# A change to a kernel

A Trainium2 kernel in raw Bass. Each change is traced through the code before it is run; then its result is given, and at the end why.

## The inputs

The reference program's inputs, by name, type and shape:

~~~text
x: float32 [3125, 128]
src: int32 [50000]
dst: int32 [50000]
edge_weight: float32 [50000]
L0_gnn_W: float32 [128, 128]
L0_gnn_a: float32 [256, 1]
L1_gnn_W: float32 [3, 128, 128]
L1_gnn_b: float32 [3, 128]
L2_gnn_W: float32 [5, 256, 256]
L2_gnn_w_ih: float32 [768, 256]
L2_gnn_w_hh: float32 [768, 256]
L2_gnn_b_ih: float32 [768]
L2_gnn_b_hh: float32 [768]
L2_gnn_l0_w: float32 [256, 384]
L2_gnn_l0_b: float32 [256]
L2_gnn_l1_w: float32 [128, 256]
L2_gnn_l1_b: float32 [128]
L3_gnn_W1: float32 [128, 128]
L3_gnn_b1: float32 [128]
L3_gnn_W2: float32 [128, 128]
L3_gnn_b2: float32 [128]
~~~

## The kernel

This version passes the check below. Parts that the changes do not touch are left out, as marked.

~~~python
import concourse.bass as bass
from concourse import mybir
from concourse.alu_op_type import AluOpType as ALU
from contextlib import ExitStack
N, D, E = 3125, 128, 50000
P = 125
T = N // P
CH = 500
NQ = CH // P
NC = N // CH
SC = NC + 1
LANE = 128
ET = -(-E // LANE)
EG = 4
WIN = 512 // T
NW = -(-N // WIN)
# ... lines 17 to 20 left out
GL, CL = 5, 3
# ... lines 22 to 27 left out
STEP = 4
PAD_SRC, PAD_DST = N + 1, -2
BATCH = 5
NBATCH = 2 * -(-ET // (2 * BATCH))
MERGE = (NW - 1) // STEP
assert (NW - 1) % STEP == 0 and NBATCH == 2 * MERGE + 2 and NBATCH * BATCH <= EG * LANE
ZF = MERGE
# ... lines 35 to 45 left out
def gnn_kernel(nc, x, src, dst, ew, aW, aA, cW, cB, gW, wih, whh, bih, bhh, l0w, l0b, l1w, l1b,
# ... lines 47 to 53 left out
    scatD = dram("scatD", (NBATCH, LANE, 2 * BATCH), i32)
# ... lines 55 to 68 left out
    with ctx:
        def sem(name):
            return ctx.enter_context(nc.semaphore(name))
# ... lines 72 to 75 left out
        with ExitStack() as c:
            def sb(name, shape, dt=f32):
                return c.enter_context(nc.sbuf_tensor(name, shape, dt))
            ecol = sb("ecol", [128, 4, EG * LANE])
            edges = dict(
# ... lines 81 to 83 left out
                keyc=ecol[:, 2],
# ... lines 85 to 92 left out
            prepare(nc, sem, PS, big, edges, x, src, dst, ew, aW, aA, gW, wih, whh, l0w, l1w, w1, w2,
                    keyD, csD, VD, whhD, l0D, l1D, w12D, xhD)
            counts(nc, sem, PS, banks, A, edges, keyD, scatD, WT, colD, rowD)
        layers(nc, sem, PS, big, A, x, aW, cW, cB, bih, bhh, l0b, l1b, b1, b2, out, WT, scatD, VD, whhD, l0D, l1D, w12D,
# ... lines 97 to 99 left out
    def sb(name, shape, dt=f32):
        size, at = 1, used[0]
        for n in shape[1:]:
            size *= n
        used[0] += -(-size // (2 if dt == f16 else 1))
        assert used[0] <= T * N // 2, name
        v = big[0:shape[0], at:used[0]]
        if dt != f32:
            v = v.bitcast(dt)
        dims = " ".join(f"d{i}" for i in range(1, len(shape)))
        kw = {f"d{i}": shape[i] for i in range(2, len(shape))}
        return v[:, 0:size].rearrange(f"p ({dims}) -> p {dims}", **kw) if len(shape) > 2 else v[:, 0:size]
# ... lines 112 to 117 left out
def prepare(nc, sem, PS, big, edges, x, src, dst, ew, aW, aA, gW, wih, whh, l0w, l1w, w1, w2,
            keyD, csD, VD, whhD, l0D, l1D, w12D, xhD):
    with ExitStack() as c:
        sb = pieces(big)
# ... lines 122 to 167 left out
        loaded, eloaded, padded, made, chain = (sem(s) for s in ("loaded", "eloaded", "padded", "made", "chain"))
        edge_t, edge_c, w_t, w_c, v_t, v_c, v_st = (
            sem(s) for s in ("edge_t", "edge_c", "w_t", "w_c", "v_t", "v_c", "v_st"))
        x_in, u_t, root_r, red_r, outs, cs_out, gathered, gath_t, gath_c = (
            sem(s) for s in ("x_in", "u_t", "root_r", "red_r", "outs", "cs_out", "gathered", "gath_t", "gath_c"))
        dve_did = sem("dve_did")
        ABC, EDGES, CS, CAND, ROWS, LESS, VAR, PAIR = range(1, 9)
        def runs(nat, rows, cols, tr, per=4):
# ... lines 176 to 187 left out
        with nc.Block() as block:
            @block.gpsimd
            def _(pool):
# ... lines 191 to 209 left out
                pool.wait_ge(dve_did, CAND)
                nc.gpsimd.partition_all_reduce(red[:].rearrange("p a w -> p (a w)"), cand[:].rearrange("p a w -> p (a w)"), 128,
                                               bass.bass_isa.ReduceOp.max).then_inc(red_r, 1)
                pool.wait_ge(dve_did, ROWS)
# ... lines 214 to 219 left out
            def _(sp):
# ... lines 221 to 228 left out
                sp.wait_ge(dve_did, EDGES)
                sp.dma_start(keyD.rearrange("(g t) e -> t g e", g=EG), key[:]).then_inc(outs, 16)
                sp.wait_ge(dve_did, CS)
                sp.dma_start(csD.rearrange("(g t) e -> t g e", g=EG), cs[:].rearrange("t g a e -> t g (a e)")).then_inc(cs_out, 16)
                sp.wait_ge(dve_did, PAIR)
                sp.dma_start(xhD, pair[:]).then_inc(outs, 16)
                sp.wait_ge(w_c, len(jobs))
                for d_, s_ in ((whhD, whhT), (l0D, l0T), (l1D, l1T), (w12D, w12T)):
                    sp.dma_start(d_, s_[:].rearrange("p a b -> p (a b)")).then_inc(outs, 16)
                sp.wait_ge(outs, 16 * 6)
            @block.tensor
            def _(pe):
# ... lines 241 to 254 left out
                pe.wait_ge(dve_did, ABC)
# ... lines 256 to 259 left out
                pe.wait_ge(dve_did, EDGES)
                pe.wait_ge(dve_did, CS)
# ... lines 262 to 279 left out
                pe.wait_ge(dve_did, LESS)
# ... lines 281 to 289 left out
            def _(act):
# ... lines 291 to 300 left out
                for i, (nat, tr, b, a, m) in enumerate(jobs):
                    act.wait_ge(w_t, i + 1)
                    nc.scalar.copy(tr[:, b, a * 128:(a + m) * 128], PS[i % 6][:, 0:m * 128]).then_inc(w_c, 1)
                act.wait_ge(dve_did, VAR)
                act.wait_ge(made, 1)
                nc.scalar.activation(st[:, 1, :], st[:, 0, :], ACT.Sqrt, bias=eps[0:P, :], scale=1.0 / D).then_inc(root_r, 1)
                for i in range(4 * GL):
# ... lines 308 to 311 left out
                    nc.scalar.copy(V[:, l % 2, (j // 2) * GATES + (j % 2) * HALF:(j // 2) * GATES + (j % 2 + 1) * HALF],
# ... lines 313 to 320 left out
            def _(dve):
                n = [0]
                def done(ins):
                    n[0] += 1
                    ins.then_inc(chain, 1)
                    dve.wait_ge(chain, n[0])
                V_ = nc.vector
                dve.wait_ge(loaded, 16 * 9)
                last = V_.tensor_copy(abc[:], acol[:, :, None].to_broadcast([128, 2, P]))
                last.then_inc(dve_did, 1)
                dve.wait_ge(eloaded, 16 * edge_dmas)
                done(V_.tensor_copy(ef[:], ei[:]))
                V_.scalar_tensor_tensor(key[:], ef[:, 0], float(N), ef[:, 1], ALU.mult, ALU.add).then_inc(dve_did, 1)
                dve.wait_ge(dve_did, EDGES)
# ... lines 335 to 338 left out
                V_.scalar_tensor_tensor(cs[:, :, 1, :], part[:], -float(P), ef[:, 0], ALU.mult, ALU.add).then_inc(dve_did, 1)
# ... lines 340 to 355 left out
                V_.tensor_scalar(cand[:, 0, :], cand[:, 0, :], -1.0, None, ALU.mult).then_inc(dve_did, 1)
# ... lines 357 to 359 left out
                done(V_.tensor_scalar(start[:, 0:NW], red[:, 0, :], -1.0, FAR, ALU.mult, ALU.add))
                done(V_.tensor_scalar(start[:, 0:NW], start[:, 0:NW], float(ET - 1), None, ALU.min))
                done(V_.tensor_scalar(hit[:], near4[:], 0.0, None, ALU.is_ge))
                done(V_.scalar_tensor_tensor(hit[:], near4[:], 3.0, hit[:], ALU.is_le, ALU.mult))
                done(V_.tensor_tensor(near4[:], near4[:], hit[:], ALU.mult))
                done(V_.tensor_reduce(place[:], near4[:], X, ALU.add))
                done(V_.tensor_tensor(picked[:], start[:].rearrange("p (b j) -> p b j", j=32),
                                      hit[:, None, :].to_broadcast([128, SB, 32]), ALU.mult))
                done(V_.tensor_reduce(tile[:], picked[:], X, ALU.add))
                done(V_.tensor_scalar(tile[:], tile[:], place[:], None, ALU.add))
                V_.tensor_copy(tilei[:], tile[:]).then_inc(dve_did, 1)
                done(V_.tensor_scalar(place[:], place[:], -float(WC // 4), None, ALU.mult))
                done(V_.tensor_scalar(woff[:], woff[:], place[:], None, ALU.add))
                done(V_.tensor_scalar(vis[:, 0, :], start[0:1, 0:NW], float(SPAN), None, ALU.add))
                done(V_.tensor_tensor(vis[:, 1, :], red[0:1, 1, :], vis[:, 0, :], ALU.subtract))
                done(V_.scalar_tensor_tensor(vis[:, 2, :], vis[:, 1, :], 0.0, wno[:], ALU.is_gt, ALU.mult))
                done(V_.tensor_reduce(top[:], vis[:, 2, 0:NW - 1], X, ALU.max))
                done(V_.tensor_scalar(top[:], top[:], 1.0, None, ALU.max))
                done(V_.tensor_scalar(vis[:, 2, :], wno[:], top[:], None, ALU.is_le))
                done(V_.memset(vis[:, 2, NW - 1:NW], 1.0))
                done(V_.scalar_tensor_tensor(vis[:, 2, :], vis[:, 1, :], 1.0, vis[:, 2, :], ALU.max, ALU.mult))
                done(V_.tensor_tensor_scan(vis[:, 3, :], vis[:, 2, :], nil[:], 0.0, ALU.add, ALU.add))
                done(V_.tensor_tensor(vis[:, 4, :], vis[:, 3, :], vis[:, 2, :], ALU.subtract))
                done(V_.scalar_tensor_tensor(vis[:, 5, :], vis[:, 0, :], RAISE, vis[:, 4, :], ALU.add, ALU.subtract))
                V_.tensor_copy(visits[:, 0, 0:NW], vis[:, 4, :])
                V_.tensor_copy(visits[:, 1, 0:NW], vis[:, 3, :])
                V_.tensor_copy(visits[:, 3, 0:1], top[:])
                done(V_.tensor_copy(visits[:, 2, 0:NW], vis[:, 5, :]))
                for g in range(EG):
                    dve.wait_ge(edge_t, g + 1)
                    V_.tensor_copy(ecol[:, :, g * LANE:(g + 1) * LANE], PS[6][:].rearrange("p (a t) -> p a t", a=4)).then_inc(edge_c, 1)
                dve.wait_ge(edge_c, EG)
                w = ecol[:, 3]
                V_.tensor_copy(wp[:, :, 3], rank[:].bitcast(f32).to_broadcast([128, EG * LANE]))
                left = [a[:].rearrange("p g e -> p (g e)") for a in (near, part)]
                for q in range(3):
                    done(V_.tensor_copy(wp[:, :, q], w))
                    if q < 2:
                        done(V_.tensor_tensor(left[q], w, wp[:, :, q], ALU.subtract))
                        w = left[q]
                dve.wait_ge(gathered, 16 * SB)
                V_.tensor_tensor(gath[:, :, 0, :], gath[:, :, 0, :], woff[:, :, None].to_broadcast([128, SB, LANE]), ALU.subtract).then_inc(dve_did, 1)
                dve.wait_ge(x_in, 16)
                bc = lambda a: a[:, :, None].to_broadcast([P, T, D])
                done(V_.tensor_reduce(st[:, 2, :], xn[:], X, ALU.add))
                done(V_.tensor_scalar(st[:, 3, :], st[:, 2, :], 1.0 / D, None, ALU.mult))
                done(V_.tensor_tensor(xn[:], xn[:], bc(st[:, 3, :]), ALU.subtract))
                done(V_.tensor_tensor(sq[:], xn[:], xn[:], ALU.mult))
                V_.tensor_reduce(st[:, 0, :], sq[:], X, ALU.add).then_inc(dve_did, 1)
                dve.wait_ge(root_r, 1)
                done(V_.reciprocal(st[:, 2, :], st[:, 1, :]))
                done(V_.tensor_scalar(st[:, 0, :], st[:, 0, :], 1.0 / D, EPS, ALU.mult, ALU.add))
                newton(V_, done, st[:, 2, :], st[:, 0, :], st[:, 1, :])
                done(V_.tensor_tensor(xn[:], xn[:], bc(st[:, 2, :]), ALU.mult))
                done(V_.tensor_scalar(sq[:], xn[:], 0.0, None, ALU.max))
                done(V_.tensor_scalar(xn[:], sq[:], UP, None, ALU.mult))
                done(V_.tensor_copy(pair[:, :, 0, :], xn[:]))
                V_.tensor_tensor(pair[:, :, 1, :], xn[:], pair[:, :, 0, :], ALU.subtract).then_inc(dve_did, 1)
                dve.wait_ge(dve_did, PAIR)
                dve.wait_ge(u_t, 1)
                done(V_.tensor_copy(uT[:].rearrange("p h d -> p (h d)"), PS[0][0:P, 0:256]))
                for h, to in enumerate((scol, tcol)):
                    done(V_.tensor_tensor(xn[:], sq[:], uT[:, h:h + 1, :].to_broadcast([P, T, D]), ALU.mult))
                    done(V_.tensor_reduce(to[:], xn[:], X, ALU.add))
                for b in range(SB):
                    dve.wait_ge(gath_t, b + 1)
                    V_.tensor_copy(wcol[:, :, b * LANE:(b + 1) * LANE],
                                   PS[6 + b % 2][:, 0:256].rearrange("p (a r) -> p a r", a=2)).then_inc(gath_c, 1)
def counts(nc, sem, PS, banks, A, edges, keyD, scatD, WT, colD, rowD):
    with ExitStack() as c:
        def sb(name, shape, dt=f32):
            return c.enter_context(nc.sbuf_tensor(name, shape, dt))
        comb, sib, keyc, wc, wp, rank, wcol, visits, tcol, scol, ident = (
            edges[n] for n in ("comb", "sib", "keyc", "wc", "wp", "rank", "wcol", "visits", "tcol", "scol", "ident"))
        pairs = sb("pairs", [128, WC], f16)
        nodes = sb("nodes", [128, P], f16)
        first = sb("first", [128, NW])
        OHP = SPAN * WC
        wide = sb("wide", [128, OHP + 2 * BATCH * LANE])
        ohp = wide[:, 0:OHP].bitcast(f16).rearrange("p (h s n) -> p h s n", h=2, s=SPAN)
# ... lines 440 to 449 stand in the diff
        far = sb("far", [128, 1])
        nzb = sb("nz", [128, SC, CH], f16)
        nz = nzb[0:P]
        zero = nzb[:].rearrange("p b n -> p (b n)").bitcast(f32)[:, 0:ZN].rearrange("p (o z) -> p o z", o=1)
        col = sb("col", [P, 4, T])
        root = sb("root", [P, 3, T])
        top = sb("top", [P, 3, T])
# ... lines 457 to 473 stand in the diff
        def windows(eng, window, merge=None, ahead=0):
            for b in range(ahead):
                merge(0, b)
            with eng.Fori(0, MERGE) as i:
                for j in range(STEP):
                    window(i * STEP + j, WIN, j)
                    if merge and j % 2:
                        b = j // 2 + ahead
                        merge(i + b // 2, b % 2)
            window(NW - 1, LAST, 0)
            if merge:
                for h in range(ahead, 2):
                    merge(MERGE, h)
        def rest(eng, window):
            end = eng.value_load(visits[0:1, 3, 0:1], min_val=1, max_val=NW - 1)
            with eng.Fori(0, end) as w:
                window(w, WIN)
            window(NW - 1, LAST)
        def span(eng, w):
            at = bass.ds(w, 1)
            return (eng.value_load(visits[0:1, 0, at], min_val=0, max_val=(ET + 3) * NW),
                    eng.value_load(visits[0:1, 1, at], min_val=1, max_val=(ET + 3) * NW))
        with nc.Block() as block:
            @block.gpsimd
            def _(pool):
                g = nc.gpsimd
                g.iota(pairs[:], [[1, WC]], base=0, channel_multiplier=0, allow_small_or_imprecise_dtypes=True).then_inc(set_, 1)
# ... lines 501 to 507 stand in the diff
                g.memset(identh[:], 0.0).then_inc(set_, 1)
                pool.wait_ge(set_, NSET)
# ... lines 510 to 520 stand in the diff
                    for h in range(2):
                        keys(2 * i + h, h)
                    sp.dma_start(WT[bass.ds(i * (LANE * ZW), LANE * ZW), :].rearrange("(p a w) o -> p a (w o)", p=LANE, w=ZN),
                                 zero.to_broadcast([128, ZW // ZN, ZN])).then_inc(zeros, 16)
                for h in range(2):
                    keys(2 * MERGE + h, h)
                sp.wait_ge(dve_did, SCAT)
                sp.dma_start(scatD.rearrange("b p c -> p b c"), scat.rearrange("p b k q -> p b (k q)")).then_inc(outs, 16)
                sp.wait_ge(dve_did, COLS)
                sp.dma_start(colD, col[:].rearrange("p a t -> p (a t)")).then_inc(outs, 16)
                sp.wait_ge(dve_did, ROWS)
                sp.dma_start(rowD.rearrange("h (k p) -> k h p", p=P), srows[:]).then_inc(outs, 16)
                sp.wait_ge(outs, 48)
                sp.wait_ge(zeros, 16 * ZF)
            @block.vector
            def _(dve):
                V_ = nc.vector
                dve.wait_ge(set_, NSET + 1)
                def window(w, n, j):
                    dve.wait_ge(win_r, w + 1)
                    V_.tensor_tensor(ohs[:, j % 2], nodes[:, None, :].to_broadcast([128, SPAN, P]),
                                     wcol[:, 1, bass.ds(w * SPAN, SPAN)][:, :, None].to_broadcast([128, SPAN, P]), ALU.is_equal)
                    for k in range(SPAN):
                        last = V_.tensor_scalar(ohp[:, j % 2, k], pairs[:], wcol[:, 0, bass.ds(w * SPAN + k, 1)], None, ALU.is_equal)
                    last.then_inc(oh_made, 1)
                windows(dve, window)
                dve.wait_ge(win_out, NW + 4)
                dve.wait_ge(win_r, NW + 2)
                def more(w, n):
                    v0, v1 = span(dve, w)
                    off = dve.value_load(visits[0:1, 2, bass.ds(w, 1)], min_val=0, max_val=ET + SPAN + int(RAISE))
                    with dve.Fori(v0, v1) as v:
                        t = nc.s_assert_within(v + off - int(RAISE), 0, EG * LANE - 1, skip_runtime_bounds_check_because=
                                               "the table of visits keeps to the edge tiles")
                        V_.tensor_scalar(ohs[:, 0, 0], nodes[:], sib[:, bass.ds(t, 1)], None, ALU.is_equal)
                        V_.tensor_scalar(ohp[:, 0, 0], pairs[:], first[:, bass.ds(w, 1)], comb[:, bass.ds(t, 1)],
                                         ALU.subtract, ALU.is_equal).then_inc(x_made, 1)
                        dve.wait_ge(x_prod, v + 1)
                        dve.sem_inc(tick, 1)
                        part = A[:, :, bass.ds(w * WIN, n)]
                        V_.tensor_tensor(part, part, PS[0][0:P, 0:n * T].rearrange("p (n a) -> p a n", a=T), ALU.add).then_inc(x_added, 1)
                        dve.wait_ge(x_added, v + 1)
                rest(dve, more)
                n = [0]
                def done(ins):
                    n[0] += 1
                    ins.then_inc(chain, 1)
                    dve.wait_ge(chain, n[0])
                nt = NBATCH * BATCH
                dve.wait_ge(eq_used, NBATCH + 2)
                bq = lambda a: a.rearrange("p (b q) -> p b q", q=BATCH)
                V_.tensor_reduce(scat[:, :, 1, :].bitcast(f32), sums[:, 0:nt, 0:3].rearrange("p (b q) k -> p b q k", q=BATCH),
                                 X, ALU.add).then_inc(dve_did, 1)
                done(V_.tensor_scalar(thr[:], rank[:].bitcast(f32), 2.5, None, ALU.mult))
                done(V_.tensor_scalar(wc[:, 0:nt], keyc[:, 0:nt], dump[:], -1.0, ALU.subtract, ALU.mult))
                done(V_.scalar_tensor_tensor(wc[:, 0:nt], sums[:, 0:nt, 3], thr[:], wc[:, 0:nt], ALU.is_gt, ALU.mult))
                V_.tensor_tensor(scat[:, :, 0, :], bq(wc[:, 0:nt]), bq(keyc[:, 0:nt]), ALU.add).then_inc(dve_did, 1)
                dve.wait_ge(dve_did, SCAT)
                V_.memset(acc, 1e30).then_inc(acc_r, SC)
                with dve.Fori(0, T) as j:
                    for b in range(SC):
                        part = acc[:, b * CH:b * CH + W[b]]
                        dve.wait_ge(nz_r, SC * j + b + 1 + SC)
                        dve.wait_ge(acc_r, SC * j + b + 1)
                        V_.scalar_tensor_tensor(part, nz[:, b, 0:W[b]], tcol[:, bass.ds(j, 1)], part, ALU.subtract, ALU.min).then_inc(acc_r, 1)
                for b in range(SC):
                    dve.wait_ge(pe_did, 1 + b + 1)
                    k = W[b] // P
                    V_.tensor_reduce(top[:, 0, b * NQ:b * NQ + k], PS[b][0:P, 0:W[b]].rearrange("p (k q) -> p k q", k=k), X, ALU.min).then_inc(acc_x, 1)
                dve.wait_ge(acc_x, SC)
                done(V_.tensor_tensor(top[:, 1, :], scol[:], top[:, 0, :], ALU.subtract))
                done(V_.scalar_tensor_tensor(top[:, 2, :], top[:, 1, :], ALPHA, top[:, 1, :], ALU.mult, ALU.max))
                V_.tensor_tensor(top[:, 0, :], scol[:], top[:, 2, :], ALU.subtract)
                done(V_.scalar_tensor_tensor(top[:, 1, :], scol[:], ALPHA, top[:, 2, :], ALU.mult, ALU.subtract))
                V_.tensor_copy(col[:, 0, :], tcol[:]).then_inc(dve_did, 1)
                V_.tensor_scalar(col[:, 1, :], tcol[:], ALPHA, None, ALU.mult)
                dve.wait_ge(pe_did, DEG_T)
                done(V_.tensor_scalar(root[:, 0, :], PS[7][0:P, 0:T], 1.0, None, ALU.add))
                V_.tensor_copy(root[:, 1, :], root[:, 0, :]).then_inc(dve_did, 1)
                dve.wait_ge(root_r, 1)
                done(V_.reciprocal(root[:, 2, :], root[:, 1, :]))
                newton(V_, done, root[:, 2, :], root[:, 0, :], root[:, 1, :])
                V_.tensor_scalar(col[:, 3, :], root[:, 2, :], UP, None, ALU.mult)
                V_.tensor_copy(col[:, 2, :], root[:, 2, :]).then_inc(dve_did, 1)
                dve.wait_ge(pe_did, ROWS_T)
                V_.tensor_copy(srows[:], PS[0][0:T, 0:256].rearrange("p (h c) -> p h c", h=2)[:, :, 0:P]).then_inc(dve_did, 1)
            @block.scalar
            def _(act):
# ... lines 609 to 631 stand in the diff
                        act.wait_ge(tp_r, SC * j + b + 1)
                        act.wait_ge(acc_r, SC * j + b + 1)
                        nc.scalar.activation(nz[:, b, 0:W[b]], PS[b][0:P, 0:W[b]], ACT.Relu, scale=-BIG, bias=far[0:P, :]).then_inc(nz_r, 1)
                act.wait_ge(dve_did, DEGREES)
                nc.scalar.activation(root[:, 1, :], root[:, 1, :], ACT.Sqrt).then_inc(root_r, 1)
            @block.tensor
            def _(pe):
                pe.sem_inc(win_r, 2)
                pe.sem_inc(eq_used, 2)
                pe.wait_ge(set_, NSET + 1)
                def window(w, n, j):
                    pe.wait_ge(win_out, w + 1)
                    pe.wait_ge(oh_made, w + 1)
                    for k in range(SPAN):
                        last = nc.tensor.matmul(PS[j][0:P, 0:WC], ohs[:, j % 2, k], ohp[:, j % 2, k], start=(k == 0), stop=(k == SPAN - 1))
# ... lines 647 to 653 stand in the diff
                                                start=True, stop=True)
                    last.then_inc(eq_used, 1)
                windows(pe, window, merge)
                def more(w, n):
                    v0, v1 = span(pe, w)
                    with pe.Fori(v0, v1) as v:
                        pe.wait_ge(x_made, v + 1)
                        nc.tensor.matmul(PS[0][0:P, 0:WC], ohs[:, 0, 0], ohp[:, 0, 0], start=True, stop=True).then_inc(x_prod, 1)
                rest(pe, more)
                pe.wait_ge(dve_did, SCAT)
                with pe.Fori(0, T) as j:
                    for b in range(SC):
                        pe.wait_ge(nz_r, SC * j + b + 1)
                        for q in range(W[b] // P):
                            a = b * NQ + q
                            tile = A[:, a, bass.ds(j * P, P)]
                            nc.tensor.matmul(PS[7][0:P, bass.ds(j, 1)], tile, oneh[:], start=(a == 0), stop=(a == T - 1))
                            last = nc.tensor.matmul(PS[b][0:P, q * P:(q + 1) * P], tile, identh[0:P, 0:P], start=True, stop=True)
                        last.then_inc(tp_r, 1)
                pe.sem_inc(pe_did, 1)
                pe.wait_ge(acc_r, SC * T + SC)
                for b in range(SC):
                    for k in range(W[b] // P):
                        last = nc.tensor.transpose(PS[b][0:P, k * P:(k + 1) * P], acc[:, b * CH + k * P:b * CH + (k + 1) * P], ident[0:P, 0:P])
                    last.then_inc(pe_did, 1)
                pe.wait_ge(dve_did, TOPS)
                for h in range(2):
                    last = nc.tensor.transpose(PS[0][0:T, h * 128:h * 128 + P], top[:, h, :], ident[0:P, 0:P])
                last.then_inc(pe_did, 1)
class Done:
    def __init__(self, eng, sem):
        self.eng, self.sem, self.n = eng, sem, 0
    def __call__(self, ins, start=None):
        self.n += 1
        ins.then_inc(self.sem, 1)
        self.eng.wait_ge(self.sem, self.n if start is None else start + self.n)
def scatter(nc, pool, sems, scat, scatD, WT, first, end):
    got, added, landed = sems
    with pool.Fori(first, end) as b:
        pool.dma_start(scat[:], scatD[bass.ds(b, 1)].rearrange("o p c -> (o p) c")).then_inc(got, 16)
        pool.wait_ge(got, 16 * b + 16)
        pool.sem_inc(landed, 1)
        for q in range(BATCH):
            nc.gpsimd.indirect_dma_start(out=WT, out_offset=bass.IndirectOffsetOnAxis(ap=scat[:, q:q + 1], axis=0),
                                         in_=scat[:, BATCH + q:BATCH + q + 1].bitcast(f32), in_offset=None,
                                         compute_op=ALU.add).then_inc(added, 16)
            pool.wait_ge(added, 16 * (BATCH * b + q + 1))
            pool.sem_inc(landed, 1)
def layers(nc, sem, PS, big, A, x, aW, cW, cB, bih, bhh, l0b, l1b, b1, b2, out, WT, scatD, VD, whhD, l0D, l1D, w12D,
           rowD, xhD, xh1D, x1D, x2D, colD, hnD, hTD, xhTD):
    with ExitStack() as c:
        def sb(name, shape, dt=f32):
            return c.enter_context(nc.sbuf_tensor(name, shape, dt))
        ident = sb("identf", [128, 128])
        identh = sb("identh", [128, 128], f16)
        col = sb("cols", [P, 4, T])
        scat = sb("scatp", [128, 2 * BATCH], i32)
        scat_sems = [sem("scat_" + n) for n in ("got", "added", "landed")]
        attention(nc, sem, PS, x, aW, rowD, xhD, xh1D, x1D, colD, A, ident, identh, col, scat, scat_sems, scatD, WT)
        convolutions(nc, sem, PS, cW, cB, scat, scat_sems, scatD, WT, xh1D, x1D, x2D, hnD, hTD, xhTD, A, ident, identh, col)
        gru(nc, sem, PS, bih, bhh, scat, scat_sems, scatD, WT, VD, whhD, hnD, hTD, A, ident)
    tail(nc, sem, PS, big, l0b, l1b, b1, b2, out, WT, l0D, l1D, w12D, x2D, hTD, xhTD)
def norm(V_, done, mid, y, xc, sq, st, relu_to):
    q = y.shape[1]
    bc = lambda a: a[:, :, None].to_broadcast([P, q, D])
    done(V_.tensor_reduce(st[:, 0, :], y, X, ALU.add))
    done(V_.tensor_scalar(st[:, 1, :], st[:, 0, :], 1.0 / D, None, ALU.mult))
    done(V_.tensor_tensor(xc, y, bc(st[:, 1, :]), ALU.subtract))
    done(V_.tensor_tensor(sq, xc, xc, ALU.mult))
    done(V_.tensor_reduce(st[:, 0, :], sq, X, ALU.add))
    mid(V_.tensor_scalar(st[:, 2, :], st[:, 0, :], 1.0 / D, EPS, ALU.mult, ALU.add))
    done(V_.reciprocal(st[:, 0, :], st[:, 3, :]))
    newton(V_, done, st[:, 0, :], st[:, 2, :], st[:, 3, :])
    if relu_to is None:
        done(V_.tensor_tensor(xc, xc, bc(st[:, 0, :]), ALU.mult))
    else:
        done(V_.tensor_tensor(xc, xc, bc(st[:, 0, :]), ALU.mult))
        done(V_.tensor_scalar(relu_to, xc, 0.0, None, ALU.max))
def attention(nc, sem, PS, x, aW, rowD, xhD, xh1D, x1D, colD, A, ident, identh, col, scat, scat_sems, scatD, WT):
    with ExitStack() as c:
        def sb(name, shape, dt=f32):
            return c.enter_context(nc.sbuf_tensor(name, shape, dt))
# ... lines 736 to 748 left out
        names = ("made", "loaded", "sr_in", "sr_free", "a_r", "z_r", "e_r", "p_r", "ph_r", "pl_r", "cell_r", "tr_r",
                 "sum_r", "hT_r", "out_r", "exp_r", "var_r", "root_r", "x_in", "x_out", "y_r", "chain", "sum_free")
        (made, loaded, sr_in, sr_free, a_r, z_r, e_r, p_r, ph_r, pl_r, cell_r, tr_r,
         sum_r, hT_r, out_r, exp_r, var_r, root_r, x_in, x_out, y_r, chain, sum_free) = (sem("a0_" + n) for n in names)
        xt = x.rearrange("(k p) d -> p k d", p=P)
        def chunks(eng, body):
            with eng.Fori(0, NC) as ch:
                body(ch, CH)
            body(NC, P)
        def cells(eng, ch, stages, lag):
# ... lines 759 to 765 left out
            with eng.Fori(1, T // UN) as g:
# ... lines 767 to 772 left out
        with nc.Block() as block:
            @block.sync
            def _(sp):
# ... lines 776 to 778 left out
                def body(ch, w):
                    k = w // P
                    sp.wait_ge(sr_free, 2 * ch + 2)
                    sp.dma_start(sr[:, :, 0:w], rowD[:, bass.ds(ch * CH, w)].rearrange("(o h) n -> o h n", o=1).to_broadcast([P, 2, w])).then_inc(sr_in, 16)
# ... lines 783 to 789 left out
                sp.sem_inc(x_in, 16)
                sp.sem_inc(x_out, 32)
# ... lines 792 to 804 left out
            def _(act):
                act.wait_ge(loaded, 48)
                def body(ch, w):
                    k = w // P
                    act.wait_ge(sr_in, 16 * ch + 16)
                    def lift(m, j, i, g):
                        act.wait_ge(pl_r, m + 1)
                        nc.scalar.activation(z[:, i, 0:w], sr[:, 1, 0:w], ACT.Identity, bias=col[:, 1, bass.ds(j, 1)]).then_inc(a_r, 1)
# ... lines 813 to 815 left out
                    def high(m, j, i, g):
                        act.wait_ge(p_r, m + 1 + 2 * UN)
                        act.wait_ge(cell_r, m - 1 + 2 * UN)
                        nc.scalar.copy(ph[:, i % 3, 0, 0:w], z[:, i, 0:w]).then_inc(ph_r, 1)
                    cells(act, ch, [lift, expo, high], 2)
                    act.sem_inc(sr_free, 1)
# ... lines 822 to 827 left out
            def _(pe):
                pe.wait_ge(made, 5)
                pe.wait_ge(loaded, 48)
                pe.sem_inc(cell_r, 2 * UN)
# ... lines 832 to 862 left out
            def _(dve):
                V_ = nc.vector
                dve.wait_ge(loaded, 48)
                dve.sem_inc(sr_free, 2)
                dve.sem_inc(p_r, 2 * UN)
                dve.sem_inc(sum_free, 1)
                dve.sem_inc(pl_r, UN)
                def body(ch, w):
# ... lines 871 to 883 left out
                    dve.sem_inc(sr_free, 1)
# ... lines 885 to 887 left out
                    def dn(ins):
                        done.n += 1
                        ins.then_inc(chain, 1)
                        dve.wait_ge(chain, ch * K_ + done.n - n0)
# ... lines 892 to 895 left out
                    dve.sem_inc(sum_free, 1)
# ... lines 897 to 903 left out
                    dve.sem_inc(y_r, 1)
# ... lines 905 to 908 left out
                    dve.sem_inc(y_r, 1)
                    dve.wait_ge(x_out, 32 * ch + 64)
                    assert done.n - n0 == K_, done.n - n0
                done = Done(dve, chain)
                chunks(dve, body)
def convolutions(nc, sem, PS, cW, cB, scat, scat_sems, scatD, WT, xh1D, x1D, x2D, hnD, hTD, xhTD, A, ident, identh, col):
    with ExitStack() as c:
        def sb(name, shape, dt=f32):
            return c.enter_context(nc.sbuf_tensor(name, shape, dt))
# ... lines 918 to 925 left out
        bias = sb("cBs", [P, CL, D])
# ... lines 927 to 932 left out
        names = ("loaded", "g_r", "agg_r", "aT_r", "o_r", "var_r", "root_r", "chain", "y_free", "x1_in", "x2_r",
                 "x2_out", "pair_r", "pair_out", "tr_r", "hs_r", "hs_out0", "hs_out1", "zset", "z_out", "var2", "root2", "chain2")
        (loaded, g_r, agg_r, aT_r, o_r, var_r, root_r, chain, y_free, x1_in, x2_r,
         x2_out, pair_r, pair_out, tr_r, hs_r, hs_out0, hs_out1, zset, z_out, var2, root2, chain2) = (sem("c_" + n) for n in names)
        hs_out = (hs_out0, hs_out1)
        def steps(eng, body):
            with eng.Fori(0, CL - 1) as l:
                with eng.Fori(0, NC) as ch:
                    body(l, ch, CH, l * SC + ch)
                body(l, NC, P, l * SC + NC)
        def last(eng, body, after):
            body(0, CH)
            with eng.Fori(0, NC // 2 - 1) as c:
# ... lines 946 to 953 left out
        with nc.Block() as block:
# ... lines 955 to 959 left out
            def _(sp):
                sp.dma_start(xr[:], xh1D).then_inc(loaded, 16)
                sp.dma_start(W[:], cW.rearrange("l p d -> p l d")).then_inc(loaded, 16)
                sp.dma_start(bias[:], cB.rearrange("(o l) d -> o l d", o=1).to_broadcast([P, CL, D])).then_inc(loaded, 16)
                sp.wait_ge(zset, 1)
                sp.dma_start(hTD[:, 1, :].rearrange("p (t n) -> p t n", n=P), zt[:].to_broadcast([128, T, P])).then_inc(z_out, 16)
                sp.wait_ge(agg_r, (CL - 1) * SC)
                sp.dma_start(x2, x1D).then_inc(x1_in, 16)
                for s_, n in ((hs_out0, 32), (hs_out1, 32)):
                    sp.sem_inc(s_, n)
# ... lines 970 to 984 left out
            def _(pe):
                pe.wait_ge(loaded, 48)
                pe.sem_inc(o_r, 1)
# ... lines 988 to 1009 left out
                pe.sem_inc(tr_r, 1)
# ... lines 1011 to 1018 left out
            def _(act):
                def step(l, ch, w, s):
# ... lines 1021 to 1023 left out
                    nc.scalar.activation(aT[:, 0:w], PS[0][:, 0:w], ACT.Copy, scale=1.0 / UP).then_inc(aT_r, 1)
# ... lines 1025 to 1027 left out
                act.sem_inc(hs_r, 2)
# ... lines 1029 to 1032 left out
                def after(ch, w, par, c):
                    act.wait_ge(tr_r, ch + 2)
                    act.wait_ge(hs_out[par], 32 * c + 32)
                    nc.scalar.copy(hs[:, par, 0:w], PS[2 + par][:, 0:w]).then_inc(hs_r, 1)
                last(act, body, after)
            @block.vector
            def _(dve):
                V_ = nc.vector
                dve.wait_ge(loaded, 48)
                dve.sem_inc(y_free, 1)
                dn2 = Done(dve, chain2)
                wide = lambda a: a[:, :, None].to_broadcast([P, T, D])
# ... lines 1045 to 1047 left out
                dve.sem_inc(g_r, SC)
                done = Done(dve, chain)
                def conv(dn, l, ch, w, s):
# ... lines 1051 to 1054 left out
                    dn(V_.tensor_tensor(y, PS[1][0:P, 0:k * D].rearrange("p (k d) -> p k d", d=D),
                                        col[:, 2, tiles][:, :, None].to_broadcast([P, k, D]), ALU.mult))
                    dve.sem_inc(y_free, 1)
                    dn(V_.tensor_tensor(y, y, bias[:, bass.ds(l, 1), :].to_broadcast([P, k, D]), ALU.add))
# ... lines 1059 to 1071 left out
                def step(l, ch, w, s):
                    k = w // P
                    dn, n = counted(s, 0, chain, K_)
# ... lines 1075 to 1077 left out
                    dn(V_.tensor_tensor(y, xr[:, tiles, :], col[:, 3, tiles][:, :, None].to_broadcast([P, k, D]), ALU.mult))
# ... lines 1079 to 1086 left out
                def body(ch, w):
# ... lines 1088 to 1095 left out
                    dve.sem_inc(x2_r, 1)
# ... lines 1097 to 1103 left out
                    dve.sem_inc(pair_r, 1)
                    assert n[0] == KL, n[0]
                last(dve, body, lambda *a: None)
def gru(nc, sem, PS, bih, bhh, scat, scat_sems, scatD, WT, VD, whhD, hnD, hTD, A, ident):
    with ExitStack() as c:
        def sb(name, shape, dt=f32):
            return c.enter_context(nc.sbuf_tensor(name, shape, dt))
# ... lines 1111 to 1121 left out
        names = ("loaded", "G_in", "V_in", "H_in", "HL_in", "agg_r", "aT_r", "r_g", "h_g", "i_g", "z_g", "r_r", "z_r", "n_r", "u1", "u2",
                 "d_r", "dz_r", "hn_r", "hn_out", "tr_r", "hi_r", "lo_r", "st_out", "bs_r", "tick")
        (loaded, G_in, V_in, H_in, HL_in, agg_r, aT_r, r_g, h_g, i_g, z_g, r_r, z_r, n_r, u1, u2,
         d_r, dz_r, hn_r, hn_out, tr_r, hi_r, lo_r, st_out, bs_r, tick) = (sem("g_" + n) for n in names)
        KEPT = (NC - 1) * NQ
        assert NC % 2 == 0
        def run(eng, sums, gates, late, copy=lambda *a: None, end=lambda l: None):
            def layer(l, halves):
                s = l * SC
                sums(l, 0, CH, s, halves, 0)
                copy(l, 0, CH, s, halves, 0)
                sums(l, 1, CH, s + 1, halves, 1)
                gates(l, 0, CH, s, halves, 0)
                copy(l, 1, CH, s + 1, halves, 1)
                with eng.Fori(1, NC // 2) as c:
                    for q in range(2):
# ... lines 1138 to 1141 left out
                        copy(l, ch, CH, s + ch, halves, q)
# ... lines 1143 to 1145 left out
                copy(l, NC, P, s + NC, halves, 0)
# ... lines 1147 to 1150 left out
            with eng.Fori(1, GL) as l:
# ... lines 1152 to 1158 left out
        with nc.Block() as block:
            @block.gpsimd
            def _(pool):
                scatter(nc, pool, scat_sems, scat, scatD, WT, SPLIT, NBATCH)
            @block.sync
            def _(sp):
# ... lines 1165 to 1175 left out
                def state(ch, s):
                    sp.wait_ge(hn_r, 2 * s + 1)
                    sp.sem_inc(tick, 1)
# ... lines 1179 to 1203 left out
                sp.sem_inc(st_out, 16)
                sp.sem_inc(hn_out, 32)
# ... lines 1206 to 1210 left out
            def _(pe):
                pe.sem_inc(z_g, 3)
                pe.sem_inc(tr_r, 1)
# ... lines 1214 to 1263 left out
            def _(act):
                act.wait_ge(bs_r, 1)
                act.sem_inc(r_r, 1)
                def high(l, ch, w, s, hf):
# ... lines 1268 to 1275 left out
                    nc.scalar.activation(to, PS[6][0:P, 0:k * 128].rearrange("p (k d) -> p k d", k=k),
                                         ACT.Copy, scale=UP).then_inc(hi_r, 1)
                def copy(l, ch, w, s, halves, par):
                    first = isinstance(ch, int) and ch == 0
                    if first and halves == 2:
                        late(l - 1, NC, P, s - 1)
                    act.wait_ge(agg_r, s + 1)
                    act.wait_ge(z_g, 2 * s + 3)
                    for half in range(halves):
                        nc.scalar.activation(aT[:, half, 0:w], SUMS[par][half][:, 0:w], ACT.Copy, scale=1.0 / UP).then_inc(aT_r, 2 // halves)
                def gates(l, ch, w, s, halves, par):
                    act.wait_ge(hn_out, 32 * s + 32)
                    act.wait_ge(tr_r, 2 * s + 1)
                    for hf in range(2):
                        m = 2 * s + hf
                        act.wait_ge(r_g, m + 1)
                        nc.scalar.activation(HN[:, hf, 0:w], PS[2][:, 0:w], ACT.Sigmoid, bias=bs[:, hf:hf + 1]).then_inc(r_r, 1)
                        act.wait_ge(z_g, m + 4)
                        nc.scalar.activation(PS[5][:, 0:w], PS[5][:, 0:w], ACT.Sigmoid, bias=bs[:, 2 + hf:3 + hf]).then_inc(z_r, 1)
                        act.wait_ge(u2, m + 1)
                        nc.scalar.activation(HN[:, hf, 0:w], HN[:, hf, 0:w], ACT.Tanh, bias=bi[:, 4 + hf:5 + hf]).then_inc(n_r, 1)
# ... lines 1297 to 1299 left out
                act.sem_inc(aT_r, 2)
                run(act, lambda *a: None, gates, late, copy)
            @block.vector
            def _(dve):
# ... lines 1304 to 1306 left out
                for s_, n in ((u1, 1), (dz_r, 1), (hn_r, 1), (lo_r, 2)):
                    dve.sem_inc(s_, n)
# ... lines 1309 to 1347 left out
def tail(nc, sem, PS, big, l0b, l1b, b1, b2, out, WT, l0D, l1D, w12D, x2D, hTD, xhTD):
    with ExitStack() as c:
        sb = pieces(big)
# ... lines 1351 to 1368 left out
        names = ("made", "loaded", "h0", "h1", "m0", "a0", "m1", "a1", "tr", "x_r", "var_r", "root_r", "chain", "xh_r", "t2", "t2c",
                 "agg", "a_r", "b_r", "o_g", "o_r", "out0", "out1", "bias_r", "w_used", "o1", "o2")
        (made, loaded, h0, h1, m0, a0, m1, a1, tr, x_r, var_r, root_r, chain, xh_r, t2, t2c,
         agg, a_r, b_r, o_g, o_r, out0, out1, bias_r, w_used, o1, o2) = (sem("t_" + n) for n in names)
        w_in = [sem(f"t_w{i}") for i in range(RING)]
        outs = (out0, out1)
# ... lines 1375 to 1377 left out
        with nc.Block() as block:
# ... lines 1379 to 1385 left out
            def _(sp):
# ... lines 1387 to 1390 left out
                for n, v in enumerate((b1, b2)):
                    sp.dma_start(bb[:, n, :], v.rearrange("(o d) -> o d", o=1).to_broadcast([P, D])).then_inc(loaded, 16)
# ... lines 1393 to 1399 left out
                for ch in range(SC):
                    sp.wait_ge(o_r, ch + 1)
                    k = wid(ch) // P
                    sp.dma_start(ot[:, ch * NQ:ch * NQ + k, :], o[:, ch % 2, 0:k, :]).then_inc(outs[ch % 2], 16)
# ... lines 1404 to 1406 left out
            def _(act):
# ... lines 1408 to 1415 left out
                def copy(ch):
                    w = wid(ch)
                    act.wait_ge(t2, ch + 1)
                    nc.scalar.copy(x3T[:, ch * CH:ch * CH + w], PS[6 + ch % 2][:, 0:w]).then_inc(t2c, 1)
                for ch in range(SC):
# ... lines 1421 to 1424 left out
                    for h in range(2):
                        last = nc.scalar.activation(y0[:, h, 0:w], PS[h][:, 0:w], ACT.Relu, bias=bl0[:, h:h + 1])
# ... lines 1427 to 1432 left out
                    nc.scalar.activation(y1[:, 0:w], PS[2][:, 0:w], ACT.Relu, bias=bl1[:, 0:1]).then_inc(a1, 1)
                    if ch:
                        copy(ch - 1)
# ... lines 1436 to 1438 left out
                copy(SC - 1)
                with act.Fori(1, T // RING) as g:
# ... lines 1441 to 1497 left out
            def _(dve):
                V_ = nc.vector
                dn = Done(dve, chain)
                dve.wait_ge(loaded, 16 * 8)
                dn(V_.tensor_tensor(bb[:, 0, :], bb[:, 0, :], bb[:, 1, :], ALU.add))
                for ch in range(SC):
# ... lines 1504 to 1513 left out
                    dve.sem_inc(xh_r, 1)
                dve.wait_ge(w_used, T)
                dve.wait_ge(t2c, SC)
                def finish(ch):
                    k = wid(ch) // P
                    dve.wait_ge(o_g, ch + 1)
                    if ch >= 2:
                        dve.wait_ge(outs[ch % 2], 16 * (ch // 2))
                    v = o[:, ch % 2, 0:k, :]
                    V_.tensor_tensor(v, PS[ch][0:P, 0:k * D].rearrange("p (k d) -> p k d", d=D), bb[:, 0:1, :].to_broadcast([P, k, D]), ALU.add).then_inc(o1, 1)
# ... lines 1524 to 1555 left out
~~~

## The check

Each version is built for the chip and then run in the instruction-level simulator with its race detector on. The run must end, and the outputs must be finite and agree with the reference within bounds. A version can fail by a data race, a semaphore race, a deadlock, NaN or inf, wrong values, a read of memory that it has not written, or a refusal by the build. The simulator fills memory that was never written with NaN and refuses most reads of bytes that still belong to an earlier tile.

## Change 1, to the kernel above

~~~diff
--- before.py
+++ after.py
@@ -440,10 +440,7 @@
         krow = wide[:, OHP:].rearrange("p (h q e) -> p h q e", h=2, q=BATCH)
         acc = wide[0:P, 0:N]
         ohs = sb("ohs", [128, 2, SPAN, P], f16)
-        gap = sb("gap", [128, BATCH, LANE])
         eq = sb("eq", [128, 2, BATCH, LANE], bf16)
-        kcol = sb("kcol", [128, 2, BATCH])
-        onef = sb("onef", [128, 1])
         oneh = sb("oneh", [P, 1], f16)
         dump = sb("dump", [128, 1])
         identh = sb("identh0", [128, 128], f16)
@@ -457,17 +454,17 @@
         srows = sb("srows", [T, 2, P])
         thr = sb("thr", [128, 1])
         scat = wcol[:].rearrange("p a r -> p (a r)").bitcast(i32)[:, 0:NBATCH * 2 * BATCH].rearrange("p (b k q) -> p b k q", k=2, q=BATCH)
-        names = ("set", "oh_made", "win_r", "win_out", "x_made", "x_prod", "x_added", "k0", "k1", "gap_r", "eq_r",
+        names = ("set", "oh_made", "win_r", "win_out", "x_made", "x_prod", "x_added", "k0", "k1", "eq_r",
                  "eq_used", "tp_r", "nz_r", "acc_r", "acc_x", "root_r", "outs", "chain",
-                 "kcol_r", "zeros", "tick", "dve_did", "pe_did")
-        (set_, oh_made, win_r, win_out, x_made, x_prod, x_added, k0, k1, gap_r, eq_r,
+                 "zeros", "tick", "dve_did", "pe_did")
+        (set_, oh_made, win_r, win_out, x_made, x_prod, x_added, k0, k1, eq_r,
          eq_used, tp_r, nz_r, acc_r, acc_x, root_r,
-         outs, chain, kcol_r, zeros, tick, dve_did, pe_did) = (sem("w_" + n) for n in names)
+         outs, chain, zeros, tick, dve_did, pe_did) = (sem("w_" + n) for n in names)
         k_in = (k0, k1)
         SCAT, TOPS, DEGREES, COLS, ROWS = 2, 3, 4, 5, 6
         DEG_T, ROWS_T = 1, SC + 2
         W = [CH] * NC + [N - NC * CH]
-        NSET = 9
+        NSET = 8
         sums = banks[:, 4:8, :].rearrange("p b (t k) -> p (b t) k", k=4)
         assert NBATCH * BATCH <= 512
         LAST = N - (NW - 1) * WIN
@@ -501,7 +498,6 @@
                 g.iota(nodes[:], [[1, P]], base=0, channel_multiplier=0, allow_small_or_imprecise_dtypes=True).then_inc(set_, 1)
                 g.iota(first[:], [[-WC, NW]], base=0, channel_multiplier=0, allow_small_or_imprecise_dtypes=True).then_inc(set_, 1)
                 g.iota(dump[:], [[0, 1]], base=DUMP, channel_multiplier=1, allow_small_or_imprecise_dtypes=True).then_inc(set_, 1)
-                g.memset(onef[:], 1.0).then_inc(set_, 1)
                 g.memset(oneh[:], 1.0).then_inc(set_, 1)
                 g.memset(zero, 0.0).then_inc(set_, 1)
                 g.memset(far[:], BIG).then_inc(set_, 1)
@@ -510,11 +506,21 @@
                 g.affine_select(out=identh[:], in_=identh[:], compare_op=ALU.not_equal, fill=1.0,
                                 base=0, pattern=[[-1, 128]], channel_multiplier=1).then_inc(set_, 1)
                 pool.wait_ge(set_, NSET + 1)
+                pool.sem_inc(eq_r, 2)
+                def merge(i, h):
+                    b = 2 * i + h
+                    pool.wait_ge(k_in[h], 16 * i + 16)
+                    pool.wait_ge(eq_used, b + 1)
+                    for q in range(BATCH):
+                        last = g.tensor_scalar(eq[:, h, q], krow[:, h, q], keyc[:, b * BATCH + q:b * BATCH + q + 1], None, ALU.is_equal)
+                    last.then_inc(eq_r, 1)
+                for b in range(NBATCH):
+                    merge(b // 2, b % 2)
             @block.sync
             def _(sp):
                 sp.wait_ge(set_, NSET)
                 def keys(b, h):
-                    sp.wait_ge(gap_r, b + 1)
+                    sp.wait_ge(eq_r, b + 1)
                     rows = keyD[bass.ds(b * BATCH, BATCH), :].rearrange("(o t) e -> o (t e)", o=1)
                     sp.dma_start(krow[:, h].rearrange("p t e -> p (t e)"), rows.to_broadcast([128, BATCH * LANE])).then_inc(k_in[h], 16)
                 with sp.Fori(0, MERGE) as i:
@@ -609,23 +615,10 @@
                 act.wait_ge(set_, NSET + 1)
                 act.sem_inc(win_out, 4)
                 act.sem_inc(nz_r, SC)
-                act.sem_inc(gap_r, 2)
                 def window(w, n, j):
                     act.wait_ge(win_r, w + 3)
                     nc.scalar.copy(A[:, :, bass.ds(w * WIN, n)], PS[j][0:P, 0:n * T].rearrange("p (n a) -> p a n", a=T)).then_inc(win_out, 1)
-                def merge(i, h):
-                    b = 2 * i + h
-                    nc.scalar.copy(kcol[:, h, :], keyc[:, bass.ds(b * BATCH, BATCH)]).then_inc(kcol_r, 1)
-                    act.wait_ge(k_in[h], 16 * i + 16)
-                    act.wait_ge(kcol_r, b + 1)
-                    act.sem_inc(tick, 1)
-                    for q in range(BATCH):
-                        last = nc.scalar.activation(gap[:, q], krow[:, h, q], ACT.Square, bias=kcol[:, h, q:q + 1], scale=-1.0)
-                    last.then_inc(gap_r, 1)
-                    act.wait_ge(gap_r, b + 3)
-                    act.wait_ge(eq_used, b + 1)
-                    nc.scalar.activation(eq[:, h], gap[:], ACT.Relu, bias=onef[:], scale=-2.0).then_inc(eq_r, 1)
-                windows(act, window, merge, ahead=1)
+                windows(act, window)
                 act.wait_ge(zeros, 16 * ZF)
                 with act.Fori(0, T) as j:
                     for b in range(SC):
@@ -647,7 +640,7 @@
                     last.then_inc(win_r, 1)
                 def merge(i, h):
                     b = 2 * i + h
-                    pe.wait_ge(eq_r, b + 1)
+                    pe.wait_ge(eq_r, b + 3)
                     for q in range(BATCH):
                         t = bass.ds(b * BATCH + q, 1)
                         last = nc.tensor.matmul(sums[:, t, :].rearrange("p o k -> p (o k)"), eq[:, h, q], wp[:, t, :].rearrange("p o k -> p (o k)"),
~~~

### Trace

1. Hunks in order.
 - Allocation: `gap`, `kcol` and `onef` go; SBUF shrinks.
 - Semaphores: `gap_r` and `kcol_r` go from both lists; NSET goes from 9 to 8.
 - Pool setup: `g.memset(onef[:], 1.0).then_inc(set_, 1)` goes.
 - Pool: `pool.sem_inc(eq_r, 2)`, then 80 unrolled `merge` calls that read `krow` and `keyc` and write `eq`.
 - SP: `keys` waits on `eq_r` instead of `gap_r`.
 - ACT: the preset of `gap_r` and all of `merge` go; `windows(act, window)`.
 - PE: the wait moves from `eq_r >= b + 1` to `b + 3`.

2. Names. Does a removed name survive? `counts` is printed whole. `onef`, `kcol`, `gap`, `gap_r` and `kcol_r` appear there only on removed lines. `tick` stays in both lists and DVE still uses it. The name string and the tuple each lose the same two entries in the same places, so the pairing holds.

3. The count of `set_`. Increments before the affine select are pairs, nodes, first, dump, oneh, zero, far and the identh memset: eight. `pool.wait_ge(set_, NSET)` needs 8. The affine select makes 9, and DVE, ACT and PE wait for NSET + 1 = 9. All are met exactly. SP starts at 8, which includes the memset of `zero` that its DMA reads.

4. Sizes. ET = 391, NBATCH = 2 * 40 = 80, WIN = 20, NW = 157, MERGE = 39. Pool merges b = 0 to 79, `merge(b // 2, b % 2)`, so 2 * i + h gives b back. The last column read is 399, inside the 512 of `keyc`. SP issues keys 0 to 77 in its loop and 78, 79 after it. PE runs merges 2i and 2i + 1 in trip i, at j = 1 and j = 3, and 78, 79 at the end. All three agree on 80 in ascending order.

5. First trips. Pool presets eq_r = 2, PE presets eq_used = 2. `sp.wait_ge(eq_r, b + 1)` passes for b = 0 (1) and b = 1 (2). Pool merge 0 waits k0 >= 16 and eq_used >= 1, runs five compares, and makes eq_r = 3. SP keys(2) waits 3, so `krow[:, 0]` is rewritten only after merge 0 has read it. PE merge 0 waits 3, reads `eq[:, 0]` and makes eq_used = 3. Pool merge 2 waits k0 >= 32 and eq_used >= 3, so `eq[:, 0]` is rewritten only after those matmuls. Both halves are closed by these waits.

6. Middle and last. For b = 40: keys waits 41, which is 2 + 39, merges 0 to 38 done; Pool waits k0 >= 336 and eq_used >= 41; PE waits 43. For b = 79: keys waits 80 (merges to 77 done), Pool waits k1 >= 640, the fortieth DMA on k1, and eq_used >= 80; PE waits 82 = 2 + 80. DVE waits eq_used >= 82. No count falls short.

7. Can the waits form a cycle? Merge b on Pool needs keys b and PE merge b - 2. Keys b needs Pool merge b - 2. PE merge b needs Pool merge b and its preceding windows, which need DVE's one-hots and ACT's copies. Neither DVE's nor ACT's windows wait on merges. Every edge goes back in b or, at the same b, from PE to Pool to keys, so the chain drains. SP's zero DMAs between keys wait on nothing.

8. Can different increments meet one wait on `eq_r`? All come from Pool. The preset of 2 precedes merge 0 in its program, and merge 0's increment also needs k0, which needs SP to have passed eq_r >= 1. Values 1 and 2 can only come from the preset; later ones come in merge order. On k0 or k1, keys b + 2 is issued only after merge b, which waited for the full count of DMA b; two DMAs never share one of them in flight. This respects the Trainium skill's warning in DMA: Bandwidth & Descriptors about increments by 16.

9. Only the last of five Pool compares increments. Does it cover the first four? The Trainium skill's GPSIMD Engine Reference warns that the eight cores do not hold each other back between instructions. It also says that each core starts the next instruction after its own share of the previous one, and that an instruction completes only once all eight cores have finished with writes landed. The fifth's completion therefore covers all five. The five read only `krow` and `keyc` and write disjoint `eq[:, h, q]`; none reads another's output, so the warning has nothing to bite on.

10. Operands. `krow[:, h, q]` is [128, 128] fp32 in SBUF, the scalar is a [128, 1] fp32 column, and the output is bf16 in SBUF. No PSUM is touched, which matters as GpSimd cannot reach it. The form (`None` second scalar, one op) is that of DVE's `pairs` compare. The Trainium skill does not list which compares GpSimd accepts; no printed rule refuses this one. Is `keyc` written by then? `prepare` writes it through the `ecol` copies, and its block ends before `counts` begins; the block's closing synchronisation is not printed. In `counts` nothing writes it: DVE writes `wc`, another slice.

11. Values. Formerly relu(1 - 2 * (key difference) squared), which is 1 on equality and at most 0 before the relu otherwise, for integer keys. Now `is_equal` yields 1 or 0. Keys are at most 3126 * 3125 - 2 = 9768748, below 2^24, hence exact. Partition and free axes of `eq` keep their roles, and 0 and 1 are exact in bf16.

12. Aliasing. `acc` covers 3125 columns of `wide`, perhaps into `krow`, depending on SPAN. Its memset follows SCAT, which follows eq_used >= 82, which follows PE merge 79, which follows eq_r >= 82, after all Pool reads. `scat` lies over `wcol`, which Pool does not read. `ohp` is a different part of `wide` from `krow`.

13. Did the ACT removal drop an order something else used? ACT afterwards writes `nz`, guarded by `act.wait_ge(zeros, 16 * ZF)` and by tp_r and acc_r. After its merges PE writes PS banks 4 to 7 again only after `pe.wait_ge(dve_did, SCAT)`, after DVE read `sums`. ACT's window copies read PS[0] to PS[3], away from `sums`. Nothing there leaned on gap_r.

14. Weighing. No fault was found. The riskiest new access is Pool's write of `eq[:, h]` against PE's reads of the same half, closed by `pool.wait_ge(eq_used, b + 1)`, with `krow` closed by `sp.wait_ge(eq_r, b + 1)`. The remaining doubt is whether the build accepts `is_equal` with a column scalar on GpSimd. The forecast is that the version will pass.

Verdict before the run: it passes the check (chance of passing: 90 in 100).

### Result

The version passed the check. It also gave the right result on a Trainium2 chip.

## Why change 1 passed

A near version was refused by the build:

~~~text
AssertionError: tensor_tensor on nc.gpsimd: is_equal with in0 dt.float32, in1 dt.float32 and out dt.bfloat16 has no Pool-engine datapath: with a floating-point out the Pool engine runs only pow, or add, subtract and mult on floating-point inputs (neuron-cc: NCC_IBIR766 "the Pool engine only supports pow/add/subtract/mult for float TensorTensor", or NCC_IXCG966 / NCC_IXCG083 when in0 is a 32- or 64-bit integer); use nc.vector.tensor_tensor
  line 95, in gnn_kernel: counts(nc, sem, PS, banks, A, edges, keyD, scatD, WT, colD, rowD)
  line 494, in counts: @block.gpsimd
  line 518, in _: merge(i, h)
[cut]
~~~

From that version to this one:

~~~diff
--- before.py
+++ after.py
@@ -512,11 +512,9 @@
                     pool.wait_ge(k_in[h], 16 * i + 16)
                     pool.wait_ge(eq_used, b + 1)
-                    g.tensor_tensor(eq[:, h], krow[:, h], keyc[:, bass.ds(b * BATCH, BATCH)][:, :, None].to_broadcast([128, BATCH, LANE]),
-                                    ALU.is_equal).then_inc(eq_r, 1)
-                with pool.Fori(0, MERGE) as i:
-                    for h in range(2):
-                        merge(i, h)
-                for h in range(2):
-                    merge(MERGE, h)
+                    for q in range(BATCH):
+                        last = g.tensor_scalar(eq[:, h, q], krow[:, h, q], keyc[:, b * BATCH + q:b * BATCH + q + 1], None, ALU.is_equal)
+                    last.then_inc(eq_r, 1)
+                for b in range(NBATCH):
+                    merge(b // 2, b % 2)
             @block.sync
             def _(sp):
~~~

The change could most easily have broken on what the Pool engine can execute. Moving the key comparison from ACT to Pool needs a compare with float input and bf16 output that the build accepts there. The near version wrote it as one `g.tensor_tensor(eq[:, h], krow[:, h], ... ALU.is_equal)`. The message states the deciding rule: with a floating-point out, Pool's `tensor_tensor` runs only pow, or add, subtract and mult on floating-point inputs. The build stopped in `merge(i, h)`.

This version keeps the compare but uses `g.tensor_scalar(eq[:, h, q], krow[:, h, q], keyc[:, ...], None, ALU.is_equal)`, five per batch, each with a one-column key. The message speaks only of `tensor_tensor`; that the scalar form is accepted is shown by this version's pass and its right result on a chip, not by a skill page. The near diff also unrolls the loop; the message does not say that this was needed.

The handshakes hold from the code: `pool.wait_ge(eq_used, b + 1)` keeps `eq[:, h]` until PE has read it, `sp.wait_ge(eq_r, b + 1)` keeps `krow[:, h]`, and PE's `b + 3` matches the preset of 2.

The trace in hindsight. The forecast was right. Step 10 decided it: it compared operands, memory and opcode with Pool and left acceptance of `is_equal` with a column scalar open. The run settles that doubt: accepted by the build and right on a chip. The trace could not know that the two-tensor form is refused.

The counts recompute: 80 batches, `set_` 8 then 9, `eq_r` and `eq_used` ending at 82, k1 at 640, largest key 9768748. 

Step 10's "another slice" for `wc` and step 13's matching of `sums` to PS banks 4 to 7 rest on left-out lines. Step 9's claim that the fifth compare covers the first four is drawn from the GPSIMD page's per-core order and completion rule.

To carry over. When an elementwise compare moves to the Pool engine, check the exact instruction form with its op and output dtype: here a float `is_equal` was refused as `tensor_tensor` and accepted as `tensor_scalar` with a one-column scalar. Then recount the ring's presets against each wait offset.
